# A change to a kernel

A Trainium2 kernel in raw Bass. Each change is traced through the code before it is run; then its result is given, and at the end why.

## The inputs

From the reference program:

~~~python
kernel_name = 'mk_seq_postln_d1_jaxref_r8_0e9e3f'
~~~

The reference program's inputs, by name, type and shape:

~~~text
L0_attn_x: float32 [4, 1024, 256]
L0_attn_Wq: float32 [256, 2048]
L0_attn_Wk: float32 [256, 512]
L0_attn_Wv: float32 [256, 512]
L0_attn_Wo: float32 [2048, 256]
L0_ffn_gate_w: float32 [8, 256]
L0_ffn_w_up: float32 [704, 256]
L0_ffn_w_gate: float32 [704, 256]
L0_ffn_w_down: float32 [256, 704]
L0_ffn_up_A: float32 [8, 16, 256]
L0_ffn_up_B: float32 [8, 704, 16]
L0_ffn_gate_A: float32 [8, 16, 256]
L0_ffn_gate_B: float32 [8, 704, 16]
L0_ffn_down_A: float32 [8, 16, 704]
L0_ffn_down_B: float32 [8, 256, 16]
~~~

## The kernel

This version passes the check below. Parts that the changes do not touch are left out, as marked.

~~~python
from contextlib import ExitStack
import concourse.bass as bass
from concourse import mybir
F32 = mybir.dt.float32
F32R = mybir.dt.float32r
BF16 = mybir.dt.bfloat16
ALU = mybir.AluOpType
ACT = mybir.ActivationFunctionType
AX = mybir.AxisListType
P = 128
D = 256
DC = D // P
B, T = 4, 1024
HEADS, KV, HD, WIN = 16, 4, 128, 64
GT2 = 512
TT2 = GT2 // P
REP = HEADS // KV
# ... lines 18 to 30 left out
RQ = DC * REP * HD
RAW = max(DC * (HEADS + 2 * KV) * HD, sum(a * b for a, b in FFN_SHAPES))
SCALE = float(HD) ** -0.5
# ... lines 34 to 39 left out
HI, LO = 0, 1
PARTS = ((HI, HI), (HI, LO), (LO, HI))
class Named:
    pass
def need(eng, sem, count):
    if isinstance(count, int) and count <= 0:
        return
    eng.wait_ge(sem, count)
# ... lines 48 to 60 left out
def product(eng, out, stationary, moving, chunks, start=True, stop=True):
    last = None
    n = len(chunks) * len(PARTS)
    for k, c in enumerate(chunks):
        for j, (a, b) in enumerate(PARTS):
            m = k * len(PARTS) + j
            last = eng.matmul(out, stationary(a, c), moving(b, c), start=start and m == 0,
# ... lines 68 to 76 left out
def expert_weights(raw, split_area, up_b, gate_b):
    w = Named()
    w.raw = carve(raw, FFN_SHAPES)
    raw_up, raw_gt, raw_up_a, raw_gt_a, raw_up_b, raw_gt_b, raw_down_a, raw_down_b, raw_down = w.raw
# ... lines 81 to 100 left out
    w.first_mask_wide = raw[:, start:start + 2 * DC * ER].bitcast(BF16).rearrange("p (k t n) -> p k t n", k=2, t=TT2)
    whole, last_gate, last_up = slice(0, WHOLE), slice(WHOLE, WHOLE + HLAST), slice(WHOLE + HLAST, HPAD)
    tail = slice(WHOLE, HID)
# ... lines 104 to 118 left out
def select(dve, keep, step, k, first_tile, end_tile):
    tiles = slice(first_tile, end_tile)
# ... lines 121 to 139 left out
    if k == 1:
        dve.tensor_scalar(mask_tok[:, 0, tiles, :], chosen[:, 0, tiles, :], 2.0, None, ALU.mult)
        routed(dve.tensor_tensor(eq, chosen[:, 1, tiles, :], chosen[:, 0, tiles, :], ALU.subtract))
        routed(dve.tensor_scalar(mask_tok[:, 1, tiles, :], eq, 2.0, None, ALU.mult))
def attention_phase(nc, sem, raw, split_area, experts, x, x_t, wq, wk, wv, wo, gate_wt, ffn_loads, x1_dram, x1t_dram, keep):
    ident, ffn_loaded = keep.ident, keep.ffn_loaded
    top, mask_tok = keep.top, keep.mask_tok
    with ExitStack() as ctx:
        def local(name, shape, dt=F32):
            return ctx.enter_context(nc.sbuf_tensor("attn_" + name, shape, dt))
        raw_wq = [carve(raw[:, g * RQ:], [(DC, REP * HD)])[0] for g in range(KV)]
        raw_wo = [carve(raw[:, g * RQ:], [(REP, D)])[0] for g in range(KV)]
        raw_wk, raw_wv = carve(raw[:, KV * RQ:], [(DC, KV * HD), (DC, KV * HD)])
        n_q, n_k = 2 * DC * HEADS * HD, 2 * DC * KV * HD
        wq_sb, wk_sb, wv_sb = (split_area[:, a:b].rearrange("p (a c n) -> p a c n", a=2, c=DC)
                               for a, b in ((0, n_q), (n_q, n_q + n_k), (n_q + n_k, n_q + 2 * n_k)))
        wo_sb = local("wo_sb", [P, 2, HEADS, D], F32R)
# ... lines 157 to 159 left out
        kt = local("kt", [P, KV, WIN + GT])
        v_sb = apart(local, "v_sb", [P, GW, 2, KV * HD], F32R, APART_V)
        q_sb = apart(local, "q_sb", [P, GW, REP, WIN], F32, APART_Q)
# ... lines 163 to 165 left out
        x1t_first = keep.turned[:, :, :].rearrange("p a (c n) -> p a c n", c=DC)
        o_sb = apart(local, "o_sb", [P, 2, 2, TT, REP, P], F32R, APART_O)
        summed = local("summed", [P, TT, D])
        minus_half = keep.minus_half
        x1_cur = keep.x1_cur
        x1t = keep.x1t_cur
        mask = local("mask", [P, P])
        mask_first = local("mask_first", [P, P])
        mask_table = local("mask_table", [P, NG, WIN])
        neg_max = local("neg_max", [P, 2 * GW])
        row_sum = local("row_sum", [P, 2 * GW])
        spare = local("spare", [P, 2 * KV + 1])
        row_inv = local("row_inv", [P, 2 * GW])
        stats = local("stats", [P, TT, 6])
        mean_var = local("mean_var", [P, TT, 2])
        var_eps = local("var_eps", [P, TT])
        rstd = local("rstd", [P, TT])
        gate_sb = local("gate_sb", [P, DC, E])
        logits, order = keep.logits, keep.order
        qp = keep.banks[0:2]
        sp = keep.banks[2:4]
        po = keep.banks[4:6]
        yp = keep.banks[6]
        mp = keep.banks[7]
        x_loaded, res_loaded = sem("x_loaded"), sem("res_loaded")
        wk_loaded, wv_loaded, gate_loaded = sem("wk_loaded"), sem("wv_loaded"), sem("gate_loaded")
# ... lines 192 to 199 stand in the diff
        xt_hi, xt_lo = sem("xt_hi"), sem("xt_lo")
        q_done, q_copied = sem("q_done"), sem("q_copied")
        k_done, k_copied, k_carried = sem("k_done"), sem("k_copied"), sem("k_carried")
        v_done, v_hi, v_lo, v_carried, v_ready = (sem("v_done"), sem("v_hi"), sem("v_lo"),
                                                  sem("v_carried"), sem("v_ready"))
        s_done, max_done, exp_done = sem("s_done"), sem("max_done"), sem("exp_done")
        inv_done, prob_ready = sem("inv_done"), sem("prob_ready")
        pt_done, pt_hi, pt_lo = sem("pt_done"), sem("pt_hi"), sem("pt_lo")
        o_done, o_hi, o_lo = sem("o_done"), sem("o_hi"), sem("o_lo")
        wo_done, y_read = sem("wo_done"), sem("y_read")
        stats_done, mean_done, var_ready, rstd_ready, x1_ready = (
            sem("stats_done"), sem("mean_done"), sem("var_ready"), sem("rstd_ready"), sem("x1_ready"))
        x1t_done, x1t_copied, logit_done, logit_copied = (
            sem("x1t_done"), sem("x1t_copied"), sem("logit_done"), sem("logit_copied"))
        mask_set = sem("mask_set")
        consts_ready = sem("consts_ready")
        route, order_ready = keep.route, keep.order_ready
        e_hi, e_lo = sem("e_hi"), sem("e_lo")
        x_tiles = x.rearrange("(n t p) d -> n p t d", t=TT, p=P)
        xt_tiles = x_t.rearrange("(c p) (n t) -> n p c t", p=P, t=GT)
        x1_tiles = x1_dram.rearrange("(n t p) d -> n p t d", t=TT, p=P)
        x1t_tiles = x1t_dram.rearrange("(c p) (n t) -> n p c t", p=P, t=GT)
        with nc.Block() as block:
            @block.sync
            def _(sp_):
                def load_x(i):
                    need(sp_, xt_lo, i)
                    sp_.dma_start(xt_raw[:, :, :], xt_tiles[i]).then_inc(x_loaded, 16)
                def load_res(i):
                    need(sp_, y_read, i)
                    sp_.dma_start(x_res[:, :, :], x_tiles[i]).then_inc(res_loaded, 16)
                def store_x1(i):
                    sp_.wait_ge(x1_ready, i + 1)
                    sp_.dma_start(x1_tiles[i], x1_cur[:, :, :]).then_inc(x1_stored, 16)
                def store_x1t(i):
                    sp_.wait_ge(x1t_copied, i + 1)
                    sp_.dma_start(x1t_tiles[i], x1t[:, :, :]).then_inc(keep.x1t_stored, 16)
                load_x(0)
                sp_.dma_start(raw_wk, wk.rearrange("(c p) n -> p c n", p=P)).then_inc(wk_loaded, 16)
                wq_rows = wq.rearrange("(c p) n -> p c n", p=P)
                wo_rows = wo.rearrange("(h p) n -> p h n", p=P)
                for g in range(KV):
                    sp_.dma_start(raw_wq[g], wq_rows[:, :, g * REP * HD:(g + 1) * REP * HD]).then_inc(wq_loaded[g], 16)
                    if g == 0:
                        sp_.dma_start(raw_wv, wv.rearrange("(c p) n -> p c n", p=P)).then_inc(wv_loaded, 16)
# ... lines 245 to 255 stand in the diff
                    load_x(i + 2)
                    load_res(i)
                    store_x1(i - 1)
                    store_x1t(i - 1)
                for i in (NG - 2, NG - 1):
                    load_res(i)
                    store_x1(i - 1)
                    store_x1t(i - 1)
                sp_.wait_ge(keep.x1t_stored, 16 * (NG - 1))
                sp_.wait_ge(q_done, 8 * NG)
                sp_.dma_start(keep.x1t_in[:, :, :], x1t_dram.rearrange("(c p) (n t) -> n p c t", p=P, t=GT2)[0])\
                    .then_inc(keep.x1t_loaded, 16)
                store_x1(NG - 1)
                store_x1t(NG - 1)
                sp_.wait_ge(ffn_loaded, 16 * len(ffn_loads))
            @block.gpsimd
            def _(pool):
                def then_wait(instruction, count):
                    instruction.then_inc(filled, 1)
                    pool.wait_ge(filled, count)
                then_wait(pool.memset(ident[:, :], 0.0), 1)
                pool.affine_select(out=ident[:, :], in_=ident[:, :], compare_op=ALU.not_equal, fill=1.0,
                                   base=0, pattern=[[-1, P]], channel_multiplier=1).then_inc(ident_ready, 1)
                pool.wait_ge(ident_ready, 1)
                then_wait(pool.memset(mask[:, :], 0.0), 2)
# ... lines 281 to 283 left out
                for half in range(2):
                    rows = slice(half * WIN, (half + 1) * WIN)
# ... lines 286 to 289 left out
                    for m in (mask, mask_first):
                        n += 1
                        then_wait(pool.affine_select(
                            out=m[rows, WIN:P], in_=m[rows, WIN:P], compare_op=ALU.is_ge, fill=NEG, base=0,
                            pattern=[[-1, WIN]], channel_multiplier=1), n)
                    table = mask_table[rows, :, :]
                    n += 1
                    then_wait(pool.affine_select(
                        out=table, in_=table, compare_op=ALU.is_gt, fill=NEG, base=0,
                        pattern=[[0, NG], [1, WIN]], channel_multiplier=-1), n)
                first = mask_table[:, :, :].rearrange("p (b g) k -> p b g k", b=B)[:, :, 0, :]
                pool.memset(first, NEG).then_inc(masks_ready, 1)
                pool.wait_ge(masks_ready, 1)
                pool.memset(kt[:, :, 0:WIN], 0.0).then_inc(carry_zero, 1)
                pool.wait_ge(carry_zero, 1)
                pool.memset(v_sb[WIN:P, 0, :, :].bitcast(F32), 0.0).then_inc(carry_zero, 1)
                pool.wait_ge(carry_zero, 2)
                pool.memset(minus_half[:, :], -0.5).then_inc(half_ready, 1)
                pool.wait_ge(half_ready, 1)
                for e in range(E):
                    pool.memset(order[:, e:e + 1], float(E - e)).then_inc(order_ready, 1)
                    pool.wait_ge(order_ready, e + 1)
                pool.memset(keep.ones[:, :], 1.0).then_inc(consts_ready, 1)
                pool.wait_ge(consts_ready, 1)
                pool.tensor_copy(keep.ident_bf[:, :], ident[:, :]).then_inc(consts_ready, 1)
                pool.wait_ge(consts_ready, 2)
# ... lines 316 to 321 stand in the diff
                    pool.tensor_tensor(rstd[:, :], var_eps[:, :], minus_half[:, 0:TT], ALU.pow).then_inc(rstd_ready, 1)
                rstd_of(0)
                with pool.Fori(1, NG - 1) as i:
                    rstd_of(i)
                pool.wait_ge(route, ROUTED_EARLY)
                pool.wait_ge(e_lo, 2)
                for k in range(2):
                    src = mask_tok[:, k, 0:TT2, :].rearrange("p t e -> p (t e)")
                    pool.tensor_copy(experts.first_mask_wide[:, k, :, :].rearrange("p t (e r) -> p (t e) r", r=R),
                                     src.unsqueeze(2).to_broadcast([P, TT2 * E, R])).then_inc(keep.mask_wide_ready, 1)
                rstd_of(NG - 1)
            @block.tensor
            def _(pe):
                def project_q(i, g):
                    s = 4 * i + g
# ... lines 337 to 343 stand in the diff
                            need(pe, k_copied, 2 * i + b + 1)
                        if isinstance(i, int) and i == 0:
                            pe.wait_ge(k_copied if g == 0 else v_lo, b + 1)
                        elif g == 2:
                            pe.wait_ge(v_lo, 2 * i + b + 1)
                        for h in range(2 * b, 2 * b + 2):
                            head = REP * g + h
                            last = product(pe, qp[b][:, (h % 2) * GT:(h % 2 + 1) * GT],
                                           lambda a, c: wq_sb[:, a, c, head * HD:(head + 1) * HD],
                                           lambda a, c: xt[:, a, c, :], range(DC))
                        last.then_inc(q_done, 1)
                def project_k(i):
                    if isinstance(i, int) and i == 0:
                        pe.wait_ge(xt_lo, 1)
                        pe.wait_ge(w_lo, AT_WK)
                    for b in range(2):
                        if not (isinstance(i, int) and i == 0):
                            pe.wait_ge(q_copied, 8 * i + b + 1)
                        for g in range(2 * b, 2 * b + 2):
                            last = product(pe, qp[b][:, (g % 2) * GT:(g % 2 + 1) * GT],
                                           lambda a, c: wk_sb[:, a, c, g * HD:(g + 1) * HD],
                                           lambda a, c: xt[:, a, c, :], range(DC))
                        last.then_inc(k_done, 1)
                def project_v(i):
                    for t in range(TT):
                        if isinstance(i, int) and i == 0:
                            pe.wait_ge(w_lo, AT_WV)
# ... lines 371 to 386 left out
                            last = pe.matmul(sp[b][:, t * P:(t + 1) * P],
                                             q_sb[:, w, 2 * pair:2 * pair + 2, :],
                                             kt[:, g, w * WIN:w * WIN + 2 * WIN], start=True, stop=True)
                        last.then_inc(s_done, 1)
                def transpose_prob(i, g):
                    s = 4 * i + g
                    for b in range(2):
                        pe.wait_ge(prob_ready, 2 * s + b + 1)
                        need(pe, o_lo, 2 * s + b - 1)
                        for t in range(4):
                            last = pe.transpose(po[b][:, t * P:(t + 1) * P], prob[:, 4 * b + t, :], ident[:, :])
                        last.then_inc(pt_done, 1)
                def head_out(i, g):
                    s = 4 * i + g
                    for b in range(2):
                        pe.wait_ge(pt_lo, 2 * s + b + 1)
                        if g == 0 and b == 0:
                            pe.wait_ge(v_ready, i + 1)
                        for w in range(2 * b, 2 * b + 2):
                            last = product(pe, po[b][:, (w % 2) * GT:(w % 2 + 1) * GT],
                                           lambda a, c: v_sb[:, w, a, g * HD:(g + 1) * HD],
                                           lambda a, c: pt_sb[:, a, w, :], (0,))
                        last.then_inc(o_done, 1)
                def project_out(i, g):
                    s = 4 * i + g
                    pe.wait_ge(o_lo, 2 * s + 2)
# ... lines 413 to 419 stand in the diff
                                           lambda a, c: o_sb[:, g % 2, a, t, h, :],
                                           lambda a, c: wo_sb[:, a, REP * g + h, :], (0,),
                                           start=(g == 0 and t == 0 and h == 0), stop=(g == KV - 1 and h == REP - 1))
                    last.then_inc(wo_done, 1)
                def transpose_x1(i):
                    pe.wait_ge(x1_ready, i + 1)
                    need(pe, logit_copied, i)
                    for c in range(DC):
                        for t in range(TT):
                            last = pe.transpose(mp[:, (c * TT + t) * P:(c * TT + t + 1) * P],
                                                x1_cur[:, t, c * P:(c + 1) * P], ident[:, :])
                    last.then_inc(x1t_done, 1)
                def gate_logits(i):
                    pe.wait_ge(x1t_copied, i + 1)
                    for t in range(TT):
                        for c in range(DC):
                            last = pe.matmul(mp[:, t * E:(t + 1) * E], x1t[:, c, t * P:(t + 1) * P],
                                             gate_sb[:, c, :], start=(c == 0), stop=(c == DC - 1))
                    last.then_inc(logit_done, 1)
                def group(i, first, last):
                    for g in range(KV):
                        transpose_prob(i, g)
                        if not (last and g == 3):
                            scores(i + (g + 1) // KV, (g + 1) % KV)
                        if not (last and g >= 2):
                            project_q(i + (g + 2) // KV, (g + 2) % KV)
                        head_out(i, g)
                        if g == 2:
                            if not last:
                                project_k(i + 1)
                            if not first:
                                transpose_x1(i - 1)
                        if g == 3:
                            if not last:
                                project_v(i + 1)
                            if not first:
                                gate_logits(i - 1)
                        if not (first and g == 0):
                            project_out(i - (g == 0), (g - 1) % KV)
                pe.wait_ge(ident_ready, 1)
                project_k(0)
                project_q(0, 0)
                scores(0, 0)
                project_v(0)
# ... lines 464 to 469 stand in the diff
                project_out(NG - 1, KV - 1)
                pe.wait_ge(keep.x1t_lo, 2)
                pe.wait_ge(e_lo, 2)
                pe.wait_ge(q_copied, 8 * NG)
                pe.wait_ge(max_done, 8 * NG)
                for bank, w in ((qp[1], experts.up_a), (sp[1], experts.gate_a)):
                    product(pe, bank[:, :], lambda a, c: w[:, a, c, :],
                            lambda a, c: x1t_first[:, a, c, :], range(DC)).then_inc(keep.z_done, 1)
                pe.wait_ge(keep.mask_wide_ready, 2)
                turn_mask_tiles(pe, (qp[0], po[1]), experts.first_mask_wide, keep.ident_bf).then_inc(keep.mask_done, 1)
                transpose_x1(NG - 1)
# ... lines 481 to 488 stand in the diff
                def prob_hi(i, g):
                    s = 4 * i + g
                    for b in range(2):
                        act.wait_ge(pt_done, 2 * s + b + 1)
                        need(act, o_done, 2 * s + b - 1)
                        act.activation(pt_sb[:, HI, 2 * b:2 * b + 2, :].rearrange("p w n -> p (w n)"),
                                       po[b][:, :], ACT.Copy).then_inc(pt_hi, 1)
                def exps(i, g, b):
                    s = 4 * i + g
                    act.wait_ge(max_done, 2 * s + b + 1)
                    need(act, pt_done, 2 * s + b - 1)
                    for t in range(4):
                        n, w = 4 * b + t, 2 * b + t // 2
                        out, src = prob[:, n, :], neg_s[:, n, :]
                        if w % 2 == 0:
                            out = out.rearrange("p (a k) -> p a k", a=2)[:, ::-1, :]
                            src = src.rearrange("p (a k) -> p a k", a=2)
                        last = act.activation(out, src, ACT.Exp, bias=neg_max[:, n:n + 1], scale=-1.0,
                                              accum_out=row_sum[:, n:n + 1])
                    last.then_inc(exp_done, 1)
                def copy_q(i, g, b):
                    s = 4 * i + g
                    act.wait_ge(q_done, 2 * s + b + 1)
                    need(act, s_done, 2 * s)
                    act.activation(q_sb[:, :, 2 * b:2 * b + 2, :].rearrange("p w h q -> p h w q"),
                                   qp[b][:, :].rearrange("p (h w q) -> p h w q", h=2, w=GW),
                                   ACT.Copy).then_inc(q_copied, 1)
                def out_hi(i, g):
                    s = 4 * i + g
                    for b in range(2):
                        act.wait_ge(o_done, 2 * s + b + 1)
                        need(act, wo_done, s - 1)
                        act.activation(o_sb[:, g % 2, HI, b, :, :].rearrange("p h (w q) -> p w h q", w=2),
                                       po[b][:, :].rearrange("p (w h q) -> p w h q", w=2, h=REP),
                                       ACT.Copy).then_inc(o_hi, 1)
                def xt_hi_of(i):
                    act.wait_ge(x_loaded, 16 * (i + 1))
                    need(act, q_done, 8 * i)
                    act.activation(xt[:, HI, :, :], xt_raw[:, :, :], ACT.Copy).then_inc(xt_hi, 1)
                def copy_k(i):
                    need(act, k_carried, i)
                    for b in range(2):
                        act.wait_ge(k_done, 2 * i + b + 1)
                        act.activation(kt[:, 2 * b:2 * b + 2, WIN:], qp[b][:, :].rearrange("p (g n) -> p g n", g=2),
                                       ACT.Copy).then_inc(k_copied, 1)
                def v_hi_of(i):
                    need(act, v_carried, i)
                    need(act, o_done, 8 * i)
                    for t in range(TT):
                        act.wait_ge(v_done, 2 * i + t + 1)
                        act.activation(v_sb[:, 2 * t + 1, HI, :], qp[t][:, :], ACT.Copy).then_inc(v_hi, 1)
                def copy_x1t(i):
                    act.wait_ge(x1t_done, i + 1)
                    need(act, keep.x1t_stored, 16 * i)
                    act.activation(x1t[:, :, :].rearrange("p c n -> p (c n)"), mp[:, :], ACT.Copy).then_inc(x1t_copied, 1)
                def group(i, first, last):
                    nearly = isinstance(i, int) and i == NG - 2
                    for g in range(KV):
                        prob_hi(i, g)
                        if last and g == KV - 1:
                            act.wait_ge(q_done, 8 * NG)
                            split_experts(experts.split_up)
                        nxt = (i + (g + 1) // KV, (g + 1) % KV)
                        nxt2 = (i + (g + 2) // KV, (g + 2) % KV)
                        for b in range(2):
                            if not (last and g == 3):
                                exps(*nxt, b)
                            if not (last and g >= 2):
                                copy_q(*nxt2, b)
                        out_hi(i, g)
                        if g == 1 and not last:
                            xt_hi_of(i + 1)
                        if g == 2:
                            if not last:
                                copy_k(i + 1)
                            if not first:
                                copy_x1t(i - 1)
                        if g == 3 and not last:
                            v_hi_of(i + 1)
                        if nearly and g in (1, 3):
                            if g == 1:
                                act.wait_ge(ffn_loaded, 16 * len(ffn_loads))
                            split_experts(experts.split_b[g // 2])
                        if last and g < 2:
                            if g == 0:
                                act.wait_ge(k_done, 2 * NG)
                                act.wait_ge(v_done, 2 * NG)
# ... lines 576 to 585 stand in the diff
                split_q(0)
                copy_k(0)
                act.wait_ge(wv_loaded, 16)
                split_hi(wv_sb[:, HI, :, :], raw_wv)
                copy_q(0, 0, 0)
                copy_q(0, 0, 1)
                split_q(1)
                exps(0, 0, 0)
                v_hi_of(0)
                exps(0, 0, 1)
                split_q(2)
                split_q(3)
                copy_q(0, 1, 0)
                copy_q(0, 1, 1)
                group(0, True, False)
                with act.Fori(1, NG - 2) as i:
                    group(i, False, False)
                group(NG - 2, False, False)
                group(NG - 1, False, True)
                act.wait_ge(o_done, 8 * NG)
                act.wait_ge(keep.x1t_loaded, 16)
                for c in range(DC):
                    act.activation(x1t_first[:, HI, c, :], keep.x1t_in[:, c, :], ACT.Copy).then_inc(keep.x1t_hi, 1)
                split_experts(experts.split_last)
                split_experts(experts.split_gate)
                copy_x1t(NG - 1)
            @block.vector
            def _(dve):
                def lo_part(out, src, hi):
                    return dve.tensor_tensor(out, src, hi.bitcast(F32), ALU.subtract)
                def stand(n):
                    dve.memset(spare[:, n:n + 1], 0.0)
                def prob_lo(i, g):
                    s = 4 * i + g
                    for b in range(2):
                        dve.wait_ge(pt_hi, 2 * s + b + 1)
                        lo_part(pt_sb[:, LO, 2 * b:2 * b + 2, :].rearrange("p w n -> p (w n)"), po[b][:, :],
                                pt_sb[:, HI, 2 * b:2 * b + 2, :].rearrange("p w n -> p (w n)")).then_inc(pt_lo, 1)
# ... lines 624 to 647 left out
                def out_lo(i, g):
                    s = 4 * i + g
                    for b in range(2):
                        dve.wait_ge(o_hi, 2 * s + b + 1)
                        lo_part(o_sb[:, g % 2, LO, b, :, :].rearrange("p h (w q) -> p w h q", w=2),
                                po[b][:, :].rearrange("p (w h q) -> p w h q", w=2, h=REP),
                                o_sb[:, g % 2, HI, b, :, :].rearrange("p h (w q) -> p w h q", w=2)).then_inc(o_lo, 1)
                def xt_lo_of(i):
                    dve.wait_ge(xt_hi, i + 1)
                    lo_part(xt[:, LO, :, :], xt_raw[:, :, :], xt[:, HI, :, :]).then_inc(xt_lo, 1)
# ... lines 658 to 668 left out
                def v_lo_of(i):
                    for t in range(TT):
                        dve.wait_ge(v_hi, 2 * i + t + 1)
                        lo_part(v_sb[:, 2 * t + 1, LO, :], qp[t][:, :], v_sb[:, 2 * t + 1, HI, :]).then_inc(v_lo, 1)
# ... lines 673 to 677 left out
                def norm_stats(i):
# ... lines 679 to 685 left out
                    last.then_inc(stats_done, 1)
                    dve.wait_ge(stats_done, i + 1)
                    stand(2 * KV)
                    for t in range(TT):
                        last = dve.bn_aggr(mean_var[:, t, :], stats[:, t, :])
                    last.then_inc(mean_done, 1)
                    dve.wait_ge(mean_done, i + 1)
                    dve.tensor_scalar(var_eps[:, :], mean_var[:, :, 1], EPS, None, ALU.add).then_inc(var_ready, 1)
                def norm_apply(i):
                    dve.wait_ge(rstd_ready, i + 1)
                    need(dve, x1_stored, 16 * i)
                    need(dve, x1t_done, i)
                    for t in range(TT):
                        last = dve.tensor_scalar(x1_cur[:, t, :], summed[:, t, :], mean_var[:, t, 0:1],
                                                 rstd[:, t:t + 1], ALU.subtract, ALU.mult)
                    last.then_inc(x1_ready, 1)
                def copy_logits(i):
                    dve.wait_ge(logit_done, i + 1)
                    dve.tensor_copy(logits[:, bass.ds(i * (TT * E), TT * E)], mp[:, 0:TT * E]).then_inc(logit_copied, 1)
                def group(i, first, last):
                    for g in range(KV):
                        nxt = (i + (g + 1) // KV, (g + 1) % KV)
                        nearly = isinstance(i, int) and i == NG - 2
                        prob_lo(i, g)
                        if last and g == KV - 1:
# ... lines 711 to 718 stand in the diff
                            norm_stats(i - 1)
                        if not (last and g == 3):
                            normalise(*nxt)
                        if g == 3 and not last:
                            carry_v(i + 1)
                        out_lo(i, g)
                        if g == 1:
                            if not last:
                                xt_lo_of(i + 1)
                            if not first:
                                norm_apply(i - 1)
                        if g == 2 and not last:
                            set_mask(i + 1)
                        if g == 3:
                            if not last:
                                v_lo_of(i + 1)
                                v_copies(i + 1)
                            if not first:
                                copy_logits(i - 1)
                        if nearly:
                            if g % 2 == 0:
                                select(dve, keep, step, g // 2, 0, EARLY)
                            else:
                                split_experts(experts.split_b[g // 2])
                        if last and g < 2:
                            split_experts(experts.split_low[g])
# ... lines 745 to 753 stand in the diff
                        splits_seen[0] += 1
                        dve.wait_ge(e_hi, splits_seen[0])
                        lo_part(out(LO), src, out(HI)).then_inc(e_lo, 1)
                def split_lo(out, raw, hi, n):
# ... lines 758 to 765 stand in the diff
                split_lo(wv_sb[:, LO, :, :], raw_wv, wv_sb[:, HI, :, :], AT_WV)
                set_mask(0)
                split_q(1)
                maxes(0, 0)
                normalise(0, 0, (0,))
# ... lines 771 to 777 stand in the diff
                dve.wait_ge(order_ready, E)
                group(NG - 2, False, False)
                group(NG - 1, False, True)
                for c in range(DC):
                    dve.wait_ge(keep.x1t_hi, c + 1)
                    lo_part(x1t_first[:, LO, c, :], keep.x1t_in[:, c, :], x1t_first[:, HI, c, :]).then_inc(keep.x1t_lo, 1)
                norm_stats(NG - 1)
                norm_apply(NG - 1)
                split_experts(experts.split_last)
                split_experts(experts.split_gate)
                copy_logits(NG - 1)
def expert_phase(nc, sem, raw, experts, x1_dram, x1t_dram, out, keep):
    NG2 = B * T // GT2
    TPB = T // P
    HALF = TT2 // 2
    with ExitStack() as ctx:
        def local(name, shape, dt=F32):
            return ctx.enter_context(nc.sbuf_tensor("ffn_" + name, shape, dt))
        up_sb, gt_sb, down_sb = experts.up, experts.gate, experts.down
        up_a_sb, gt_a_sb, down_a_sb = experts.up_a, experts.gate_a, experts.down_a
        up_b_sb, gt_b_sb, down_b_sb = experts.up_b, experts.gate_b, experts.down_b
        [product_z, c_rows, gated, mixed_sb, _, y_masked] = carve(raw, [(4, GT2), (4, GT2), (2, GT2), (1, GT2), (1, P), (2, GT2)])
        ident, x1t_in, x1t_loaded, top, mask_tok = keep.ident, keep.x1t_in, keep.x1t_loaded, keep.top, keep.mask_tok
        minus_half, ident_bf, ones = keep.minus_half, keep.ident_bf, keep.ones
        x1_res = local("x1_res", [P, TT2, D])
        x1t = [keep.turned[:, :, :].rearrange("p a (c n) -> p a c n", c=DC), local("x1t", [P, 2, DC, GT2], F32R)]
# ... lines 804 to 854 left out
        def rows_of(j):
            return slice(0, HLAST if j == HC - 1 else P)
# ... lines 857 to 860 left out
        def lo_place(j, k):
            if j == HC - 1:
                return parts[HLAST:P, j % 2, k, HI, :]
            return parts[:, j % 2, k, LO, :]
        def down_product(pe, out_, stationary, moving, j, weights_first, start, stop):
            if j < HC - 1:
                return product(pe, out_, stationary, moving, (0,), start, stop)
            a, b = (LO, HI) if weights_first else (HI, LO)
            pe.matmul(out_, stationary(HI, 0), moving(HI, 0), start=start, stop=False, skip_group_check=True)
            return pe.matmul(out_, stationary(a, 0), moving(b, 0), start=False, stop=stop, skip_group_check=True)
        def each_group(eng, group):
            group(0, 0)
            group(1, 1)
            with eng.Fori(1, NG2 // 2 - 1) as m:
# ... lines 875 to 878 left out
        with nc.Block() as block:
            @block.sync
            def _(sp_):
                def load_x1t(n):
                    need(sp_, x1t_lo, 2 * n)
                    sp_.dma_start(x1t_in[:, :, :], x1t_tiles[n]).then_inc(x1t_loaded, 16)
                def load_res(n):
                    need(sp_, out_read, TT2 * n)
                    sp_.dma_start(x1_res[:, :, :], x1_tiles[n]).then_inc(res_loaded, 16)
                def store(n, first=0, end=TT2):
                    sp_.wait_ge(norm_done, TT2 * n + end)
                    sp_.dma_start(out_tiles[n][:, first:end, :], summed[:, first:end, :]).then_inc(out_stored, 16)
                sp_.wait_ge(keep.x1_stored, 16 * NG)
                sp_.wait_ge(keep.x1t_stored, 16 * NG)
                load_x1t(1)
                load_res(0)
                with sp_.Fori(1, NG2 - 1) as n:
# ... lines 896 to 902 left out
                sp_.wait_ge(out_stored, 16 * (NG2 + 1))
            @block.gpsimd
            def _(pool):
# ... lines 906 to 927 left out
                def z_delta_lo(n, p):
                    pool.wait_ge(z_hi, 4 * n + 2)
                    pool.tensor_tensor(z_delta[:, p, 0, LO, :], product_z[:, 1, :], z_delta[:, p, 0, HI, :].bitcast(F32),
                                       ALU.subtract).then_inc(z_up_delta_lo, 1)
                def sum_y(n):
                    pool.wait_ge(y_read, 2 * n + 2)
                    pool.tensor_tensor(y_masked[:, 0, :], y_masked[:, 1, :], y_masked[:, 0, :], ALU.subtract).then_inc(y_summed, 1)
# ... lines 935 to 957 left out
            def _(pe):
# ... lines 959 to 974 left out
                def base(n, p, j):
# ... lines 976 to 980 left out
                    cols = slice(j * P, (j + 1) * P)
                    if j == HC - 1:
                        product(pe, pair[j % 2][0][:, :], lambda a, c: up_sb[:, a, c, cols],
                                lambda a, c: x1t[p][:, a, c, :], range(DC), stop=False)
                    for k, (w, wb) in enumerate(((up_sb, up_b_sb), (gt_sb, gt_b_sb))):
# ... lines 986 to 988 left out
                        if j < HC - 1:
                            product(pe, bank_[:, :], lambda a, c: w[:, a, c, cols],
# ... lines 991 to 997 left out
                        last = product(pe, bank_[:, :], lambda a, c: wb[:, a, cols],
# ... lines 999 to 1005 left out
                def delta(n, p, j):
                    u = HC * n + j
                    pe.wait_ge(gate_done, 2 * u + 1)
                    cols = slice(j * P, (j + 1) * P)
                    for k, wb in enumerate((up_b_sb, gt_b_sb)):
                        if j == 0:
                            pe.wait_ge((z_up_delta_lo, z_gate_delta_lo)[k], n + 1)
                        last = product(pe, pair[j % 2][0 if j == HC - 1 else k][:, :], lambda a, c: wb[:, a, cols],
# ... lines 1014 to 1092 left out
            def _(act):
                def turned_hi(n, p):
                    for c in range(DC):
                        act.wait_ge(x1t_loaded, 16 * (n + 1))
                        act.activation(x1t[p][:, HI, c, :], x1t_in[:, c, :], ACT.Copy).then_inc(x1t_hi, 1)
                def copy_masks(n, p, banks=pair[0]):
                    act.wait_ge(mask_done, n + 1)
                    need(act, y_read, 2 * n - 2)
                    act.activation(mask_rows[:, p, 0, :], banks[0][:, :], ACT.Copy).then_inc(mask_copied, 1)
                    act.activation(mask_delta[:, p, :], banks[1][:, :], ACT.Copy).then_inc(mask_copied, 1)
                def copy_weights(n, p, banks):
                    act.wait_ge(c_done, n + 1)
                    for k in range(2):
                        act.activation(c_rows[:, 2 * p + k, :], banks[k][:, :], ACT.Copy).then_inc(c_copied, 1)
                def z_hi_of(n, p, which, k):
                    act.wait_ge(z_masked, 4 * n + 2 * k + which + 1)
                    act.activation((z_first, z_delta)[which][:, p, k, HI, :], product_z[:, 2 * k + which, :], ACT.Copy).then_inc(z_hi, 1)
# ... lines 1110 to 1118 left out
                def part_hi_of(n, j, k):
# ... lines 1120 to 1126 left out
                    act.activation(parts[rows, j % 2, k, HI, :], (gated, mixed_sb)[k][rows, 0, :],
                                   ACT.Copy).then_inc(part_hi, 1)
                def y_hi_of(n):
                    act.wait_ge(y_summed, n + 1)
                    need(act, fold_done, TT2 * n)
                    act.activation(y_parts[:, HI, :], y_masked[:, 0, :], ACT.Copy).then_inc(y_hi, 1)
# ... lines 1133 to 1161 left out
                act.activation(down_sb[:, HI, :, :], experts.raw_down, ACT.Copy).then_inc(down_hi, 1)
# ... lines 1163 to 1167 left out
            def _(dve):
                def lo_part(out_, src, hi):
                    return dve.tensor_tensor(out_, src, hi.bitcast(F32), ALU.subtract)
                def turned_lo(n, p):
                    for c in range(DC):
                        dve.wait_ge(x1t_hi, 2 * n + c + 1)
                        lo_part(x1t[p][:, LO, c, :], x1t_in[:, c, :], x1t[p][:, HI, c, :]).then_inc(x1t_lo, 1)
# ... lines 1175 to 1183 left out
                def z_lo_of(n, p, which, k):
                    dve.wait_ge(z_hi, 4 * n + 2 * k + which + 1)
                    both = (z_first, z_delta)[which][:, p, k, :, :]
                    done = z_gate_delta_lo if which == 1 else z_lo
                    lo_part(both[:, LO, :], product_z[:, 2 * k + which, :], both[:, HI, :]).then_inc(done, 1)
# ... lines 1189 to 1208 left out
                def part_lo_of(n, j, k):
# ... lines 1210 to 1212 left out
                    lo_part(lo_place(j, k), (gated, mixed_sb)[k][rows, 0, :],
                            parts[rows, j % 2, k, HI, :]).then_inc(part_lo, 1)
# ... lines 1215 to 1220 left out
                def y_lo_of(n):
                    dve.wait_ge(y_hi, n + 1)
                    lo_part(y_parts[:, LO, :], y_masked[:, 0, :], y_parts[:, HI, :]).then_inc(y_lo, 1)
# ... lines 1224 to 1243 left out
                def norm_apply(n, first=0, end=TT2):
                    dve.wait_ge(rstd_ready, TT2 * n + end)
                    for t in range(first, end):
                        last = dve.tensor_scalar(summed[:, t, :], summed[:, t, :], mean_var[:, t, 0:1],
                                                 rstd[:, t:t + 1], ALU.subtract, ALU.mult)
# ... lines 1249 to 1264 left out
                def group(n, p):
                    first = isinstance(n, int) and n == 0
                    last = isinstance(n, int) and n == NG2 - 1
                    for j in range(HC):
                        gate(n, j, 0)
                        if first and j == 0:
                            dve.wait_ge(down_hi, 1)
                            lo_part(down_sb[:, LO, :, :], experts.raw_down, down_sb[:, HI, :, :]).then_inc(down_lo, 1)
                            dve.wait_ge(down_lo, 1)
                            dve.memset(down_sb[HLAST:P, LO, HC - 1, :].bitcast(F32), 0.0).then_inc(down_lo, 1)
# ... lines 1275 to 1317 left out
                softmax_step(dve.tensor_tensor(by_seq, by_seq, seq_maxes, ALU.subtract))
# ... lines 1319 to 1324 left out
                dve.tensor_tensor(y_masked[:, 0, :], y_masked[:, 1, :], y_masked[:, 0, :], ALU.subtract).then_inc(y_summed, 1)
# ... lines 1326 to 1331 left out
def build(nc, x, x_t, wq, wk, wv, wo, gate_wt, w_up, w_gate, w_down, up_a, up_b, gate_a, gate_b, down_a, down_b, out):
    x1_dram = nc.dram_tensor("x1_dram", [B * T, D], F32, kind="Internal").ap()
    x1t_dram = nc.dram_tensor("x1t_dram", [D, B * T], F32, kind="Internal").ap()
    with ExitStack() as ctx:
        def sem(name):
            return ctx.enter_context(nc.semaphore(name))
# ... lines 1338 to 1358 left out
        raw = sbuf("raw", [P, RAW])
        split_area = sbuf("split_area", [P, 2 * DC * (HEADS + 2 * KV) * HD], F32R)
        experts = expert_weights(raw, split_area, sbuf("up_b_sb", [P, 2, HPAD], F32R), sbuf("gt_b_sb", [P, 2, HPAD], F32R))
# ... lines 1362 to 1364 left out
        r_up, r_gate, r_up_a, r_gate_a, r_up_b, r_gate_b, r_down_a, r_down_b, r_down = experts.raw
# ... lines 1366 to 1372 left out
        attention_phase(nc, sem, raw, split_area, experts, x, x_t, wq, wk, wv, wo, gate_wt, ffn_loads, x1_dram, x1t_dram, keep)
        expert_phase(nc, sem, raw, experts, x1_dram, x1t_dram, out, keep)
# ... lines 1375 to 1398 left out
~~~

## The check

Each version is built for the chip and then run in the instruction-level simulator with its race detector on. The run must end, and the outputs must be finite and agree with the reference within bounds. A version can fail by a data race, a semaphore race, a deadlock, NaN or inf, wrong values, a read of memory that it has not written, or a refusal by the build. The simulator fills memory that was never written with NaN and refuses most reads of bytes that still belong to an earlier tile.

## Change 1, to the kernel above

~~~diff
--- before.py
+++ after.py
@@ -192,8 +192,19 @@
         x1_stored = keep.x1_stored
         wq_loaded = [sem(f"wq_loaded{g}") for g in range(KV)]
         wo_loaded = [sem(f"wo_loaded{g}") for g in range(KV)]
-        AT_WK, AT_WQ, AT_WV, AT_WO = 1, (2, 4, 5, 6), 3, (7, 8, 9, 10)
+        AT_WK, AT_WQ, AT_WV = 1, (2, 4), 3
         w_hi, w_lo = sem("w_hi"), sem("w_lo")
+        later_hi, later_lo = sem("later_hi"), sem("later_lo")
+        LATER_Q = 2
+        def wq_ready(eng, g):
+            if g < LATER_Q:
+                eng.wait_ge(w_lo, AT_WQ[g])
+            else:
+                eng.wait_ge(later_lo, g - LATER_Q + 1)
+        def wo_ready(eng, g):
+            eng.wait_ge(later_lo, KV - LATER_Q + g + 1)
+        def columns(g):
+            return slice(g * REP * HD, (g + 1) * REP * HD)
         ident_ready, masks_ready, filled = sem("ident_ready"), sem("masks_ready"), sem("filled")
         carry_zero = sem("carry_zero")
         half_ready = sem("half_ready")
@@ -245,11 +256,11 @@
                 sp_.dma_start(gate_sb[:, :, :], gate_wt.rearrange("(c p) n -> p c n", p=P)).then_inc(gate_loaded, 16)
                 load_x(1)
                 for g in range(KV):
-                    sp_.wait_ge(w_lo, AT_WQ[g])
+                    wq_ready(sp_, g)
                     sp_.dma_start(raw_wo[g], wo_rows[:, g * REP:(g + 1) * REP, :]).then_inc(wo_loaded[g], 16)
                 load_x(2)
                 load_res(0)
-                sp_.wait_ge(w_lo, AT_WO[-1])
+                wo_ready(sp_, KV - 1)
                 for out, src in ffn_loads:
                     sp_.dma_start(out, src).then_inc(ffn_loaded, 16)
                 with sp_.Fori(1, NG - 2) as i:
@@ -316,6 +327,15 @@
                 for k, pad in enumerate(experts.pads):
                     pool.memset(pad.bitcast(F32), 0.0).then_inc(consts_ready, 1)
                     pool.wait_ge(consts_ready, 3 + k)
+                def split_later(n, out, raw_, hi):
+                    pool.wait_ge(later_hi, n)
+                    pool.tensor_tensor(out, raw_, hi.bitcast(F32), ALU.subtract).then_inc(later_lo, 1)
+                    pool.wait_ge(later_lo, n)
+                for g in range(LATER_Q, KV):
+                    split_later(g - LATER_Q + 1, wq_sb[:, LO, :, columns(g)], raw_wq[g], wq_sb[:, HI, :, columns(g)])
+                for g in range(KV):
+                    heads = slice(g * REP, (g + 1) * REP)
+                    split_later(KV - LATER_Q + g + 1, wo_sb[:, LO, heads, :], raw_wo[g], wo_sb[:, HI, heads, :])
                 def rstd_of(i):
                     pool.wait_ge(var_ready, i + 1)
                     need(pool, x1_ready, i)
@@ -337,7 +357,7 @@
                     if g == 0:
                         pe.wait_ge(xt_lo, i + 1)
                     if isinstance(i, int) and i == 0:
-                        pe.wait_ge(w_lo, AT_WQ[g])
+                        wq_ready(pe, g)
                     for b in range(2):
                         need(pe, q_copied, 2 * s + b - 1)
                         if g == 1:
@@ -413,7 +433,7 @@
                     if g == 0:
                         need(pe, y_read, i)
                     if isinstance(i, int) and i == 0:
-                        pe.wait_ge(w_lo, AT_WO[g])
+                        wo_ready(pe, g)
                     for t in range(TT):
                         for h in range(REP):
                             last = product(pe, yp[:, t * D:(t + 1) * D],
@@ -464,6 +484,7 @@
                 project_q(0, 1)
                 group(0, True, False)
                 pe.wait_ge(gate_loaded, 16)
+                wo_ready(pe, KV - 1)
                 with pe.Fori(1, NG - 1) as i:
                     group(i, False, False)
                 group(NG - 1, False, True)
@@ -481,8 +502,8 @@
                 gate_logits(NG - 1)
             @block.scalar
             def _(act):
-                def split_hi(out, raw):
-                    act.activation(out, raw, ACT.Copy).then_inc(w_hi, 1)
+                def split_hi(out, raw, done=w_hi):
+                    act.activation(out, raw, ACT.Copy).then_inc(done, 1)
                 def split_experts(weights):
                     for out, src in weights:
                         act.activation(out(HI), src, ACT.Copy).then_inc(e_hi, 1)
@@ -576,10 +597,10 @@
                             split_experts(experts.split_low[g])
                         if first:
                             act.wait_ge(wo_loaded[g], 16)
-                            split_hi(wo_sb[:, HI, g * REP:(g + 1) * REP, :], raw_wo[g])
+                            split_hi(wo_sb[:, HI, g * REP:(g + 1) * REP, :], raw_wo[g], later_hi)
                 def split_q(g):
                     act.wait_ge(wq_loaded[g], 16)
-                    split_hi(wq_sb[:, HI, :, g * REP * HD:(g + 1) * REP * HD], raw_wq[g])
+                    split_hi(wq_sb[:, HI, :, columns(g)], raw_wq[g], w_hi if g < LATER_Q else later_hi)
                 xt_hi_of(0)
                 act.wait_ge(wk_loaded, 16)
                 split_hi(wk_sb[:, HI, :, :], raw_wk)
@@ -711,8 +732,6 @@
                             split_experts(experts.split_up)
                         if not (last and g == 3):
                             maxes(*nxt)
-                        if first and g == 0:
-                            split_q(3)
                         if g == 2 and not last:
                             carry_k(i + 1)
                         if g == 1 and not first:
@@ -745,9 +764,6 @@
                             if g == 0:
                                 dve.wait_ge(e_lo, splits_seen[0])
                                 dve.memset(experts.down_a[HLAST:P, LO, HC - 1, :].bitcast(F32), 0.0).then_inc(keep.pad_zero, 1)
-                        if first:
-                            heads = slice(g * REP, (g + 1) * REP)
-                            split_lo(wo_sb[:, LO, heads, :], raw_wo[g], wo_sb[:, HI, heads, :], AT_WO[g])
                 step, splits_seen = [0], [0]
                 def split_experts(weights):
                     for out, src in weights:
@@ -758,8 +774,7 @@
                     dve.wait_ge(w_hi, n)
                     lo_part(out, raw, hi).then_inc(w_lo, 1)
                 def split_q(g):
-                    cols = slice(g * REP * HD, (g + 1) * REP * HD)
-                    split_lo(wq_sb[:, LO, :, cols], raw_wq[g], wq_sb[:, HI, :, cols], AT_WQ[g])
+                    split_lo(wq_sb[:, LO, :, columns(g)], raw_wq[g], wq_sb[:, HI, :, columns(g)], AT_WQ[g])
                 xt_lo_of(0)
                 split_lo(wk_sb[:, LO, :, :], raw_wk, wk_sb[:, HI, :, :], AT_WK)
                 split_q(0)
@@ -771,7 +786,6 @@
                 v_lo_of(0)
                 normalise(0, 0, (1,))
                 v_copies(0)
-                split_q(2)
                 group(0, True, False)
                 with dve.Fori(1, NG - 2) as i:
                     group(i, False, False)
~~~

### Trace

1. The hunks, in order.
   - Semaphores: `AT_WO` goes and `AT_WQ` shrinks to (2, 4). `later_hi`, `later_lo`, `LATER_Q = 2`, `wq_ready`, `wo_ready` and `columns` are new.
   - Sync: the `raw_wo[g]` loads wait through `wq_ready`; the ffn loads wait through `wo_ready(sp_, 3)`.
   - GpSimd: six `split_later` subtractions, for wq groups 2 and 3 and wo groups 0 to 3, stand before `rstd_of`.
   - Tensor: `project_q` and `project_out` use the new waits at i = 0, and `wo_ready(pe, 3)` is added before the loop.
   - Scalar: `split_hi` takes a semaphore. wq 2, 3 and wo count on `later_hi`; the rest stay on `w_hi`.
   - Vector: `split_q(3)`, `split_q(2)` and the wo splits go; `columns` replaces `cols`.

2. The first question is whether the counts match. Scalar's `w_hi` order is wk (1), `split_q(0)` (2), wv (3), `split_q(1)` (4). Vector's `split_lo` uses AT_WK 1, AT_WQ[0] 2, AT_WV 3, AT_WQ[1] 4 and increments `w_lo` in that order. `later_hi` order on Scalar is `split_q(2)` (1), `split_q(3)` (2), then wo g = 0..3 in `group(0, True, False)` (3..6). GpSimd waits n = 1, 2 for g = 2, 3, then 4 - 2 + g + 1 = 3..6. `wq_ready` gives 1 and 2 for g = 2, 3; `wo_ready` gives 3..6. All agree. Each counter has one incrementing engine, and `pool.wait_ge(later_lo, n)` stands between successive increments.

3. Are the new operands legal on GpSimd? `pool.tensor_tensor(out, raw_, hi.bitcast(F32), ALU.subtract)` reads raw (F32 SBUF) and split_area or wo_sb (F32R SBUF), and writes F32R SBUF. No PSUM operand appears. The unchanged expert phase has `pool.tensor_tensor(z_delta[:, p, 0, LO, :], product_z[:, 1, :], z_delta[:, p, 0, HI, :].bitcast(F32), ALU.subtract)`, the same form on the same engine. Shapes: wq is [128, 2, 512] for all three; wo is [128, 4, 256] for all three. The three-dimensional strided pattern `wq_sb[:, LO, :, columns(g)]` has a unit inner step. This closes.

4. Could the split deadlock at the start? GpSimd reaches `split_later` after its constants. Its previous instructions wait only on its own counters; `pads` are in memory touched by lines partly left out. `later_hi` 1 needs Scalar's `split_q(2)`, which follows `exps(0, 0, 1)`. That needs maxes(0,0), which need scores(0,0), masks and q group 0. Masks are issued by GpSimd before the splits. Tensor meets `wq_ready(pe, 2)` only in `group(0)` g = 0 through `project_q(0, 2)`, after Scalar's `split_q(2)` can run. Scalar's `split_q(3)` follows at once and `wq_loaded[3]` comes from an unconditional Sync load.

5. Does `rstd_of(0)` come too late because GpSimd now waits for `later_lo` 6? `later_hi` 6 is Scalar's wo split at g = 3 of group(0), behind `wo_loaded[3]`. Sync loads `raw_wo[3]` after `wq_ready(sp_, 3)`, `later_lo` 2, which GpSimd reaches with `later_hi` 2. Does group(0) on any engine need `rstd_ready`? Vector's `norm_apply(i - 1)` stands under `if not first`, so rstd 1 is first wanted in i = 1, g = 1. Tensor's `transpose_x1` is likewise not first. No cycle through rstd.

6. Does Scalar reach wo split 3 in group(0)? It needs exps(1,0), copy_q(1,1), `out_hi(0,3)`, `v_hi_of(1)`. Tensor's `project_out(0, g-1)` for g = 1..3 needs `later_lo` 3, 4, 5. Project_out(0,0) is in Tensor's g = 1 body, after `head_out(0,1)`. Scalar splits wo 0 at the end of its g = 0 body, which needs o_done of g = 0 but nothing of Tensor's g = 1 end. For `out_hi(0, g)`, `need(act, wo_done, s - 1)` at g = 2 needs wo_done 1, hence `later_lo` 3, from Scalar's g = 0. At g = 3 it needs wo_done 2, `later_lo` 4, Scalar's g = 1. No cycle. project_out(0,3) runs in group 1, where i is a loop register.

7. Inside the loop, `project_out(i - (g == 0), ...)` at i register has no wait. Is group 0's wo g = 3 protected? `wo_ready(pe, KV - 1)` before the `Fori` waits `later_lo` 6. Tensor there has completed group(0) issue, including `project_v(1)` and `project_q(1,1)`. Scalar's g = 3 in group 0 needs exps(1,0) from scores(1,0), issued in Tensor's group(0), and v_done from project_v(1), also there. It closes without a cycle.

8. Do the raw buffers collide? `raw_wo[g]` is `carve(raw[:, g * RQ:], ...)`, the same columns as `raw_wq[g]`: RQ = 2·4·128 = 1024 and wo takes 4·256 = 1024. The overwrite needs both readers of raw_wq[g] done. For g = 2, 3 the lo subtraction on GpSimd is last, after the hi by `later_hi`; Sync waits for `later_lo` 1, 2. For g = 0, 1 it waits for `w_lo` 2, 4. The ffn loads overwrite raw wholly: they wait for `later_lo` 6, which covers every wq and wo group. They also need raw_wk and raw_wv read; earlier `w_lo` 4 (the g = 1 wait on Sync) covers wk (1) and wv (3), since Vector increments in that order.

9. Do other engines' accesses to raw or split_area rely on the removed Vector order? Vector formerly did the wo splits, so its later writes into split_area or raw were issued after them. `split_experts` on Scalar writes `experts.split_b` at i = NG - 2 after `ffn_loaded`, which follows `later_lo` 6; Vector's lo waits on `e_hi`. Writing up_a and the like in split_area at the last group waits for `k_done` and `v_done`, and `split_up` waits for `q_done` 8·NG. Tensor read wq with later_lo met, so the GpSimd writes precede.
   The new GpSimd writes could also meet `experts.pads`, memset before the splits; those same-queue writes go where lines left out define them. They were ordered against `wo_sb` or split_area use only if disjoint or awaited, and the diff does not alter their early position.

10. Does Tensor read wq g = 2, 3 in later groups with the order established? project_q(0,2) and (0,3) wait on `later_lo` 1, 2 at i = 0 and in program order precede i ≥ 1. In Python, `i + (g + 2) // KV` for group(0) gives ints; g = 2, 3 give i = 1, groups 0 and 1, already awaited at i = 0 with `w_lo` 2 and 4. This holds.

11. Does `split_hi` write wo's hi half with anything outstanding? wo_sb is a local tensor written first here; Tensor's reads wait for `later_lo`, which follows `later_hi` on GpSimd. Vector no longer reads those bytes.

12. Does another user of `w_lo` or `AT_WO` survive? The printed uses are `AT_WK`, `AT_WV`, `AT_WQ[g]` for g < 2, and project_v's waits. `wq_ready` guards g ≥ 2. Inside Vector's group, `first` stays used and `splits_seen` is untouched.
   Semaphores rise by two; the Trainium skill gives 256 per NeuronCore. The printed ones in attention number well under a hundred; the expert phase's list is left out, so that total cannot be formed.

13. Shared ports: the Trainium skill says VectorE and GpSimd arbitrate for a port pair by exclusive lock, a delay only. It also warns that consecutive Pool instructions do not hold the eight cores together; each split is followed by its `later_lo` wait, and each reads only its own partitions.

14. Forecast. Counts, reuse of raw, and group order close. The riskiest new access is Tensor's read of wo group 3 in the register loop, closed by `wo_ready(pe, KV - 1)` before `pe.Fori`. GpSimd's delayed `rstd_of(0)` closes since group(0) never wants rstd. The version is expected to pass.

Verdict before the run: it passes the check (chance of passing: 85 in 100).

### Result

The version passed the check. It also gave the right result on a Trainium2 chip.

## Why change 1 passed

A near version failed with a data race:

~~~text
RaceCondition: Single-core race (core 0)
READ(attn_wo_sb) without proper synchronization with prior op WRITE(attn_wo_sb) which is Pool instruction #40, but this READ is only synchronized with Pool instructions through #39.
Prior Instruction I-236 :  PL TensorTensor wait:S[later_hi]>=6 out=[dt.float32r@attn_wo_sb_set+7168:[[8192, 128], [1, 1024]]] in=[dt.float32@raw_set+3072:[[7296, 128], [1, 1024]], dt.float32@attn_wo_sb_set+3072:[[8192, 128], [1, 1024]]] op=AluOpType.subtract  update:S[later_lo]++1
[cut]
~~~

From that version to this one:

~~~diff
--- before.py
+++ after.py
@@ -485,4 +485,5 @@
                 group(0, True, False)
                 pe.wait_ge(gate_loaded, 16)
+                wo_ready(pe, KV - 1)
                 with pe.Fori(1, NG - 1) as i:
                     group(i, False, False)
~~~

The weak place is the last `wo` group. `project_out` waits for the `wo` split only under `if isinstance(i, int) and i == 0`, and `group` calls `project_out(i - (g == 0), (g - 1) % KV)`. So `project_out(0, 3)` runs inside `pe.Fori`, where `i` is a register and the wait is skipped. Straight-line `group(0, True, False)` waits only through `wo_ready(pe, 2)`, which is `later_lo` 5. The added `wo_ready(pe, KV - 1)` waits for 6 before the loop.

The near version lacks only that line. Its message names the Pool write with `later_hi`>=6 at `attn_wo_sb_set+7168`. That is 4096 (the LO half) plus 12·256, group 3. The read was synchronized through #39 but not #40. The reader is not printed; it is likely `project_out(0, 3)`.

Before the change, Vector wrote these bytes at the end of its g = 3 body in group 0. Tensor's `head_out(1, 0)` waits for `pt_lo` 9 and 10 from later Vector instructions, so that wait covered the write. Moving the split to GpSimd removed this cover. The rule comes from the message: a read must be synchronized with the producing engine through its write. That the near version fails on a chip is not run.

The trace in hindsight. Step 7 decided it: it asked whether the register loop leaves `wo` group 3 unguarded and closed that with `wo_ready(pe, KV - 1)`, the line whose absence raced in the near version. Steps 4 to 6, on deadlock, are borne out by the run ending. Step 8's "overwrite raw wholly" and step 9's account of `split_area` and `experts.pads` rested on left-out lines; the simulator run reported no race there. The chip result stands separately: it shows a right result on a Trainium2 chip, and does not show every ordering to be safe.

To carry over. When a producer moves to another engine, look for reads that were covered only by a wait for a later instruction of the old engine, above all a first read that a one-step lag pushes into a register loop where an `i == 0` wait is skipped.
